# A change to a kernel

A Trainium2 kernel in raw Bass for eight cores. Each change is traced through the code before it is run; then its result is given, and at the end why.

## The inputs

From the reference program:

~~~python
kernel_name = 'mk_seq_postln_d2_jaxref_1024_2daa23'
~~~

The reference program's inputs, by name, type and shape, before any split over the cores:

~~~text
L0_attn_x: float32 [4, 4096, 1024]
L0_attn_ln1_g: float32 [1024]
L0_attn_ln1_b: float32 [1024]
L0_attn_Wq: float32 [1024, 1024]
L0_attn_Wkv: float32 [1024, 128]
L0_attn_Wo: float32 [1024, 1024]
L0_attn_ln2_g: float32 [1024]
L0_attn_ln2_b: float32 [1024]
L0_ffn_gate_W: float32 [8, 1024]
L0_ffn_gate_b: float32 [8]
L0_ffn_wi_W: float32 [4096, 1024]
L0_ffn_wi_b: float32 [4096]
L0_ffn_wo_W: float32 [1024, 4096]
L0_ffn_wo_b: float32 [1024]
L0_ffn_lora_A: float32 [8, 4, 1024]
L0_ffn_lora_B: float32 [8, 4096, 4]
L1_attn_W_Q: float32 [1024, 1024]
L1_attn_W_K: float32 [1024, 1024]
L1_attn_W_V: float32 [1024, 1024]
L1_attn_W_Kp: float32 [1024, 1024]
L1_attn_W_O: float32 [1024, 1024]
L1_attn_ln_gamma: float32 [1024]
L1_attn_ln_beta: float32 [1024]
L1_ffn_router_weight: float32 [8, 1024]
L1_ffn_router_bias: float32 [8]
L1_ffn_gate_up_proj: float32 [8, 4096, 1024]
L1_ffn_gate_up_proj_bias: float32 [8, 4096]
L1_ffn_down_proj: float32 [8, 1024, 2048]
L1_ffn_down_proj_bias: float32 [8, 1024]
~~~

## The kernel

This version passes the check below. Parts that the changes do not touch are left out, as marked.

~~~python
import numpy as np
from contextlib import ExitStack
import concourse.bass as bass
import concourse.mybir as mybir
from concourse.bass_utils import run_bass_kernel_spmd
F32 = mybir.dt.float32
BF16 = mybir.dt.bfloat16
U32 = mybir.dt.uint32
I32 = mybir.dt.int32
AF = mybir.ActivationFunctionType
OP = mybir.AluOpType
AX = mybir.AxisListType.X
D = 1024
S = 4096
HALF = 2048
NT = 16
NKT = 32
NH = 16
DH = 64
KC = 32
NP = KC // 2
FF = 4096
NE = 8
EPS = 1e-5
NB = 39
NP12 = 12
BIG = 1.0e6
TOK = HALF + 128
X3_ORDER = (0, 1, 2, 4, 5, 6, 7, 8, 9, 10, 11, 3, 12, 13, 14, 15)
SEMS = [
    "const_dve", "const_pool", "dma_rflag", "dve_chain", "act_chain",
    "dma_lnc", "dma_bc", "dma_wq", "dma_wkv", "dma_wo",
    "dma_own0", "dma_own1", "dma_own2", "dma_own3", "dma_oth0", "dma_oth1",
    "gr_var", "gr_rstd", "bound_sq", "bound_root", "vv_set", "xn_ready", "xn_tr", "xnT_ready", "q_mm", "q_evac", "k_mm", "v_mm", "k_evac", "v_evac",
    "sq_ready", "sq_mm", "max_ready", "max_tr", "bound_neg", "bound_bc", "bound_ready",
    "qk_done", "exp_done", "pv_done", "o_evac", "oa_ready",
    "wo_mm", "wo_evac", "x1_ready",
    "dma_wi0", "dma_wi1", "dma_fo0", "dma_fo1", "x1_tr", "x1T_ready", "glog_mm", "rsel_ready", "rsel_tr",
    "rselT_ready", "wi_mm", "relu_done", "fo_used", "fo_mm", "y_evac", "x2_ready", "masks_set",
    "dma_w1a", "dma_w1b", "c_piece", "c_mm", "c_evac", "c_sq", "c_rnorm", "c_unit", "c_m", "c_nt", "c_rsum",
    "x3_ready", "dma_x3b", "dma_dump", "x3_tr", "x3T_ready", "rlog_mm", "lsub_ready", "rexp_done",
    "sel_ready", "pre_mm", "comb_ready", "pairs_ready", "dma_list", "rows_ready", "dma_slots", "slots_split",
    "slots_tr", "slots_ready", "comb_tr", "combT_ready", "bias_mm", "yi_ready", "dma_yi", "dma_dnb",
    "consts_ready", "dma_fill", "dma_rt",
    "dma_xg0", "dma_xg1", "xg_tr", "xgT_ready", "gu_mm", "g_evac", "sig_done", "u_evac", "act_ready",
    "bsel_ready", "dn0_mm", "dn_piece", "osb_ready", "dma_y", "dma_yt0", "dma_yt1", "dma_bw", "dma_bs", "dma_rb", "dma_rw", "dma_cast",
    "out_ready", "dma_out0", "dma_out1", "zero_ready",
] + [f"dma_w{i}" for i in range(NP12)]
class Chain:
    def __init__(self, eng, sem):
        self.e, self.sem, self.n = eng, sem, 0
    def tick(self, ins):
        ins.then_inc(self.sem, 1)
        self.n += 1
    def wait(self):
        self.e.wait_ge(self.sem, self.n)
def build_nc():
    nc = bass.Bass("TRN2", target_bir_lowering=False)
    io = {}
    def din(name, shape, dt=F32):
        io[name] = nc.dram_tensor(name, shape, dt, kind="ExternalInput").ap()
    din("xb", [S, D])
    din("rowflag", [128, 1])
    din("lnv", [6, D]); din("lnc", [128, 16])
    din("wq", [128, 8 * D]); din("wkv", [128, 8 * 128]); din("wo", [128, 8 * D])
# ... lines 66 to 73 left out
    io["out"] = nc.dram_tensor("out", [HALF, D], F32, kind="ExternalOutput").ap()
    wbf = nc.dram_tensor("wbf", [NE * NP12 * 128, 4096], BF16, kind="Internal").ap()
    x3b = nc.dram_tensor("x3b", [TOK, D], BF16, kind="Internal").ap()
    yacc = nc.dram_tensor("yacc", [TOK, D], F32, kind="Internal").ap()
    lists = nc.dram_tensor("lists", [NE * HALF, 2], F32, kind="Internal").ap()
    with ExitStack() as STK:
        def sb(name, shape, dt, stack=STK):
            return stack.enter_context(nc.sbuf_tensor(name, shape, dt))
        resid = sb("resid", [128, NT * D], F32)
        idf = sb("idf", [128, 128], F32)
        idb = sb("idb", [128, 128], BF16)
        ones = sb("ones", [128, 128], F32)
        ones_bf = sb("ones_bf", [1, 512], BF16)
        cvals = sb("cvals", [128, 4], F32)
        rflag = sb("rflag", [128, 1], F32)
        stat = sb("stat", [128, 32], F32)
        lnt = sb("lnt", [128, D], F32)
        nwt = sb("nwt", [128, 4], F32)
        tril8 = sb("tril8", [128, 64], F32)
        stg1 = sb("stg1", [8, D], F32)
        with ExitStack() as P1:
            pA = [P1.enter_context(nc.psum_tensor(f"pA{i}", [128, 512], F32)) for i in range(2)]
            pP = P1.enter_context(nc.psum_tensor("pP", [128, 512], F32))
            pR = pP[:, 256:512].bitcast(BF16)
            pY = [P1.enter_context(nc.psum_tensor(f"pY{i}", [128, 512], F32)) for i in range(4)]
            with ExitStack() as P5:
                pC = P5.enter_context(nc.psum_tensor("pC", [128, 512], F32))
            pCb = P1.enter_context(nc.psum_tensor("pCb", [128, 1024], BF16))
        with ExitStack() as P0:
            pX = [P0.enter_context(nc.psum_tensor(f"pX{i}", [128, 1024], BF16)) for i in range(2)]
            pq = [P0.enter_context(nc.psum_tensor(f"pq{i}", [128, 512], F32)) for i in range(2)]
            pk = P0.enter_context(nc.psum_tensor("pk", [128, 512], F32))
            pv = P0.enter_context(nc.psum_tensor("pv", [128, 512], F32))
            psq = P0.enter_context(nc.psum_tensor("psq", [128, 512], F32))
            pbd = P0.enter_context(nc.psum_tensor("pbd", [128, 512], F32))
        with ExitStack() as P4:
            pQ = [P4.enter_context(nc.psum_tensor(f"pQ{i}", [128, 1024], F32)) for i in range(2)]
            pO = P4.enter_context(nc.psum_tensor("pO", [128, 1024], F32))
            pS = P4.enter_context(nc.psum_tensor("pS", [128, 1024], F32))
        with ExitStack() as P2:
            pG = [P2.enter_context(nc.psum_tensor(f"pG{i}", [128, 512], F32)) for i in range(2)]
            pU = [P2.enter_context(nc.psum_tensor(f"pU{i}", [128, 512], F32)) for i in range(2)]
            pD0 = P2.enter_context(nc.psum_tensor("pD0", [128, 1024], F32))
            with ExitStack() as P3:
                pD1 = P3.enter_context(nc.psum_tensor("pD1", [128, 1024], F32))
            pT = P2.enter_context(nc.psum_tensor("pT", [128, 2048], BF16))
            pD = [pD0, pD1]
        s = {n: STK.enter_context(nc.semaphore(n)) for n in SEMS}
# ... lines 122 to 124 left out
            def a(name, shape, dt):
                return sb(name, shape, dt, SA)
# ... lines 127 to 152 left out
        with ExitStack() as SB:
            def b(name, shape, dt):
                return sb(name, shape, dt, SB)
# ... lines 156 to 176 left out
            tf = [b(f"tfC{i}", [128, 256], F32) for i in range(3)]
            fb = [b(f"fbC{i}", [128, 256], BF16) for i in range(3)]
            rnm = b("rnmC", [128, 256], F32)
            Vt = b("VtC", [32, D], BF16)
            Vk = b("VkC", [128, D], BF16)
            Vj = b("VjC", [128, 2 * 512], BF16)
            NTc = b("NTC", [128, 8 * 256], BF16)
            Mp = b("MpC", [128, 2 * 1024], BF16)
            Pu = b("PuC", [128, 1024], BF16)
            PT = b("PTC", [128, 1024], BF16)
            Zt = b("ZtC", [32, D], BF16)
            ZT = b("ZTC", [128, 256], BF16)
            msk = b("mskC", [32, D], BF16)
            Ek = b("EkC", [32, 128], BF16)
            Ej = b("EjC", [32, 8 * 128], BF16)
            blkd = b("blkdC", [128, 128], F32)
            smx = b("smxC", [128, 16], F32)
        zm = Mp[:, :].bitcast(F32)
        sq = Pu[:, 0:512].bitcast(F32)
        with ExitStack() as SD:
            def d(name, shape, dt):
                return sb(name, shape, dt, SD)
            xg = [d(f"xg{i}", [128, 2 * D], BF16) for i in range(2)]
            xgT = [d(f"xgT{i}", [128, 8 * 256], BF16) for i in range(2)]
            with ExitStack() as SX:
                combT = sb("combT", [8, NT * 128], F32, SX)
            actT = d("actT", [128, 16 * 256], BF16)
            wE = d("wE", [128, NP12 * 4096], BF16)
            rwT_sb = d("rwT_sb", [128, 8 * NE], BF16)
            rb_sb = d("rb_sb", [1, NE], F32)
            tri = d("tri", [128, 128], BF16)
            onesb = d("onesb", [128, 128], BF16)
            cf = d("cf", [128, 256], F32)
            Lg = d("Lg", [128, 128], F32)
            rank = d("rank", [128, 128], F32)
            sel = d("sel", [128, 128], F32)
            selb = d("selb", [128, 128], BF16)
# ... lines 214 to 240 left out
        x3T = [wE[:, 11 * 4096 + D * i:11 * 4096 + D * (i + 1)] for i in range(2)]
# ... lines 242 to 247 left out
        def sp_program(e):
# ... lines 249 to 264 left out
            e.dma_start(out=bbc2[:], in_=io["lnv"][3:4, :].broadcast_to([128, D])).then_inc(s["dma_bc"], 16)
            e.wait_ge(s["zero_ready"], 1)
            e.dma_start(out=yacc[HALF:TOK, :], in_=lnt[:, :]).then_inc(s["dma_dump"], 16)
            e.dma_start(out=x3b[HALF:TOK, :], in_=lnt[:, 0:512].bitcast(BF16)).then_inc(s["dma_dump"], 16)
            e.dma_start(out=stg1[0:8, 0:D], in_=io["dnb"][:, :]).then_inc(s["dma_dnb"], 16)
            e.wait_ge(s["x1_ready"], NT)
            e.dma_start(out=gb_sb[:], in_=io["gbv"][:, :]).then_inc(s["dma_bs"], 16)
            e.dma_start(out=wib_sb[:], in_=io["wib"][:, :]).then_inc(s["dma_bs"], 16)
            e.dma_start(out=gbcC[:], in_=io["lnv"][4:5, :].broadcast_to([128, D])).then_inc(s["dma_bc"], 16)
            e.dma_start(out=bbcC[:], in_=io["lnv"][5:6, :].broadcast_to([128, D])).then_inc(s["dma_bc"], 16)
            e.wait_ge(s["c_evac"], 46)
            e.wait_ge(s["x3_ready"], 12)
            e.dma_start(out=rb_sb[:], in_=io["rbv"][:, :]).then_inc(s["dma_rb"], 16)
            e.dma_start(out=gub_sb[:], in_=io["gub"][:, :]).then_inc(s["dma_rt"], 16)
            e.wait_ge(s["zero_ready"], 2)
            e.dma_start(out=lists[:, :].rearrange("(r c) two -> r (c two)", c=128), in_=Gs
                        ).then_inc(s["dma_fill"], 16)
# ... lines 282 to 286 left out
            def load_y(t):
                if t >= 2:
                    e.wait_ge(s["out_ready"], t - 1)
                e.dma_start(out=ytile[t % 2], in_=yacc[t * 128:(t + 1) * 128, :]
                            ).then_inc(s[f"dma_yt{t % 2}"], 16)
            for t in range(2):
                load_y(t)
            for t in range(NT):
                e.wait_ge(s["out_ready"], t + 1)
                e.dma_start(out=io["out"][t * 128:(t + 1) * 128, :],
                            in_=outb[:, (t % 2) * D:(t % 2 + 1) * D]).then_inc(s[f"dma_out{t % 2}"], 16)
# ... lines 298 to 301 left out
        def pool_program(e):
# ... lines 303 to 346 left out
            def load_wi(gid):
                if gid >= 2:
                    e.wait_ge(s["wi_mm"], 4 * (gid - 1))
                e.dma_start(out=wibuf[:, (gid % 2) * 4096:(gid % 2 + 1) * 4096],
                            in_=io["wiT"][gid % 8, :, :]).then_inc(s[f"dma_wi{gid % 2}"], 16)
            def load_fo(fid):
                if fid >= 2:
                    e.wait_ge(s["fo_used"], fid - 1)
                e.dma_start(out=wobuf[:, (fid % 2) * 4096:(fid % 2 + 1) * 4096],
                            in_=io["woT"][fid % 8, :, :]).then_inc(s[f"dma_fo{fid % 2}"], 16)
            def load_w1(k):
                if k >= 2:
                    e.wait_ge(s["c_piece"], k - 1)
                e.dma_start(out=w1r[:, (k % 2) * 2048:(k % 2 + 1) * 2048], in_=io["w1"][k, :, :]
                            ).then_inc(s["dma_w1b" if k % 2 else "dma_w1a"], 16)
# ... lines 362 to 383 left out
            def pairs_of_keys(pr):
                e.wait_ge(s["c_unit"], 3)
                if pr >= 2:
                    e.wait_ge(s["c_mm"], 6 + 8 * (pr // 2 - 1) + 6)
                e.tensor_tensor(out=Mp[:, (pr % 2) * 1024:(pr % 2 + 1) * 1024].rearrange("p (j k) -> p j k", k=32),
                                in0=fb[1][:, pr * 32:(pr + 1) * 32].unsqueeze(2).broadcast_to([128, 32, 32]),
                                in1=fb[2][:, pr * 32:(pr + 1) * 32].unsqueeze(1).broadcast_to([128, 32, 32]),
                                op=OP.mult).then_inc(s["c_m"], 1)
            def window():
                yield
                for k in range(16):
                    if k + 2 < 20:
                        load_w1(k + 2)
                    if k == 3:
                        e.wait_ge(s["c_evac"], 2)
                        e.tensor_mul(sq, tf[0][:], tf[0][:]).then_inc(s["c_sq"], 1)
                    yield
                for i in range(3):
                    e.wait_ge(s["c_rnorm"], i + 1)
                    e.tensor_mul(fb[i][:], tf[i][:], rnm[:]).then_inc(s["c_unit"], 1)
                    if i < 2:
                        e.wait_ge(s["c_evac"], 3 + i)
                        e.wait_ge(s["c_mm"], 2 + i)
                        e.tensor_mul(sq, tf[i + 1][:], tf[i + 1][:]).then_inc(s["c_sq"], 1)
# ... lines 408 to 488 left out
            def gather_x(bk):
                if bk >= 2:
                    e.wait_ge(s["xg_tr"], bk - 1)
                for h in range(2):
                    e.indirect_dma_start(out=xg[bk % 2][:, h * D:(h + 1) * D], out_offset=None, in_=x3b[:, :],
                                         in_offset=bass.IndirectOffsetOnAxis(
                                             ap=toku[:, 2 * bk + h:2 * bk + h + 1], axis=0)
                                         ).then_inc(s[f"dma_xg{bk % 2}"], 16)
            def load_piece(bk, i):
                e.wait_ge(s[f"dma_w{i}"], 16 * (bk + 1))
                e.indirect_dma_start(out=wE[:, i * 4096:(i + 1) * 4096], out_offset=None, in_=wbf[:, :],
                                     in_offset=bass.IndirectOffsetOnAxis(
                                         ap=widx[:, bk * NP12 + i:bk * NP12 + i + 1], axis=0),
                                     bounds_check=piece_end, oob_is_err=False
                                     ).then_inc(s[f"dma_w{i}"], 16)
            def add_half(bk, h):
                k = 2 * bk + h
                e.wait_ge(s["osb_ready"], k + 1)
                if k > 0:
                    e.wait_ge(s["dma_y"], 16 * k)
                e.indirect_dma_start(out=yacc[:, :],
                                     out_offset=bass.IndirectOffsetOnAxis(ap=toku[:, k:k + 1], axis=0),
                                     in_=osb[bk % 2][:, h * D:(h + 1) * D], in_offset=None,
                                     compute_op=OP.add).then_inc(s["dma_y"], 16)
# ... lines 513 to 534 left out
            def transpose_x(gr, c8):
                i = gr * 8 + c8
                if c8 == 0:
                    e.wait_ge(s["xn_ready"], 4 * gr + 4)
                if i >= 2:
                    e.wait_ge(s["xnT_ready"], i - 1)
                for tt in range(4):
                    o = tt * D + c8 * 128
                    mm = e.transpose(pX[i % 2][:, tt * 128:(tt + 1) * 128], xnb[:, o:o + 128], idb[:])
                mm.then_inc(s["xn_tr"], 1)
            def sum_squares(n):
                e.wait_ge(s["sq_ready"], n + 1)
                for tt in range(4):
                    mm = e.matmul(psq[:, n * 8 + tt * 2:n * 8 + tt * 2 + 2],
                                  q2[:, (n % 2) * 512 + tt * 128:(n % 2) * 512 + (tt + 1) * 128], blk[:, 0:2],
                                  start=True, stop=True, skip_group_check=True)
                mm.then_inc(s["sq_mm"], 1)
# ... lines 552 to 600 left out
            def scores(x):
                if x >= 2:
                    e.wait_ge(s["exp_done"], x - 1)
                pair, kc = x // KC, x % KC
                for hh in range(2):
                    mm = e.matmul(pQ[x % 2][:, hh * 512:(hh + 1) * 512],
                                  kT[hh * 64:(hh + 1) * 64, kc * 128:(kc + 1) * 128],
                                  qT[hh * 64:(hh + 1) * 64, pair * 512:(pair + 1) * 512], start=True, stop=True,
                                  skip_group_check=True, tile_position=(hh * 64, 0))
                mm.then_inc(s["qk_done"], 1)
            def values(x):
                pair, kc = x // KC, x % KC
                e.wait_ge(s["exp_done"], x + 1)
                if kc == 0 and pair > 0:
                    e.wait_ge(s["o_evac"], pair)
                for hh in range(2):
                    o = kc * 192 + (64 if hh == 0 else 0)
                    mm = e.matmul(pO[:, hh * 512:(hh + 1) * 512], vv[:, o:o + 128],
                                  pTs[:, (x % 3) * 1024 + hh * 512:(x % 3) * 1024 + (hh + 1) * 512],
                                  start=(kc == 0), stop=(kc == KC - 1), skip_group_check=True)
                mm.then_inc(s["pv_done"], 1)
# ... lines 622 to 657 left out
            def transpose_x1(n, piece):
                k = 8 * n + piece
                if piece < 2 and n > 0:
                    e.wait_ge(s["relu_done"], 32 * n)
                if k >= 2:
                    e.wait_ge(s["x1T_ready"], k - 1)
                o = (4 * n + piece // 2) * D + (piece % 2) * 512
                for c4 in range(4):
                    mm = e.transpose(pA[piece % 2][:, c4 * 128:(c4 + 1) * 128],
                                     resid[:, o + c4 * 128:o + (c4 + 1) * 128], idf[:])
                mm.then_inc(s["x1_tr"], 1)
# ... lines 669 to 685 left out
            def transpose_rsel(n):
                e.wait_ge(s["rsel_ready"], n + 1)
                for tl in range(4):
                    mm = e.transpose(pR[:, tl * 128:(tl + 1) * 128], rsel[:, tl * 128:(tl + 1) * 128], idb[:])
                mm.then_inc(s["rsel_tr"], 1)
            def proj_piece(k):
                e.wait_ge(s["dma_w1b" if k % 2 else "dma_w1a"], 16 * (k // 2 + 1))
# ... lines 693 to 888 left out
            def transpose_slots(bk):
                e.wait_ge(s[f"dma_xg{bk % 2}"], 32 * (bk // 2 + 1))
                if bk == 0:
                    e.wait_ge(s["yi_ready"], NT)
                elif bk >= 2:
                    e.wait_ge(s["osb_ready"], 2 * (bk - 1))
                for h in range(2):
                    for c8 in range(8):
                        mm = e.transpose(pT[:, h * D + c8 * 128:h * D + (c8 + 1) * 128],
                                         xg[bk % 2][:, h * D + c8 * 128:h * D + (c8 + 1) * 128], idb[:])
                mm.then_inc(s["xg_tr"], 1)
# ... lines 900 to 945 left out
        def act_program(e):
            ch = Chain(e, s["act_chain"])
            def copy_xT(gr, c8):
                i = gr * 8 + c8
                e.wait_ge(s["xn_tr"], i + 1)
                if c8 == 0 and gr >= 2:
                    e.wait_ge(s["v_mm"], gr - 1)
                e.activation(out=xnT[gr % 2][:, c8 * 512:(c8 + 1) * 512], in_=pX[i % 2][:, 0:512], func=AF.Identity,
                             scale=lnc[:, c8:c8 + 1], bias=lnc[:, 8 + c8:9 + c8]).then_inc(s["xnT_ready"], 1)
            def group_root(gr):
                o = (gr % 2) * 8
                e.wait_ge(s["gr_var"], gr + 1)
                ch.tick(e.activation(out=rs4[:, o + 4:o + 8], in_=rs4[:, o:o + 4], func=AF.Ln))
                ch.wait()
                e.activation(out=rs4[:, o:o + 4], in_=rs4[:, o + 4:o + 8], func=AF.Exp, scale=-0.5
                             ).then_inc(s["gr_rstd"], 1)
# ... lines 962 to 966 left out
            for gr in range(8):
                for c8 in range(8):
# ... lines 969 to 972 left out
                    if gr < 4:
                        n = gr * 8 + c8
                        e.wait_ge(s["q_mm"], n + 1)
                        e.copy(out=qT[:, n * 512:(n + 1) * 512], in_=pq[n % 2][:, 0:512]).then_inc(s["q_evac"], 1)
                e.wait_ge(s["k_mm"], gr + 1)
                e.copy(out=kT[:, gr * 512:(gr + 1) * 512], in_=pk[:, 0:512]).then_inc(s["k_evac"], 1)
                e.wait_ge(s["v_mm"], gr + 1)
                e.copy(out=vv[:, gr * 4 * 192:(gr + 1) * 4 * 192].rearrange("p (k c) -> p k c", c=192)[:, :, 64:128],
# ... lines 981 to 983 left out
            ch.wait()
            e.activation(out=sc1[0:1, 7:8], in_=sc1[0:1, 6:7], func=AF.Exp, scale=0.5).then_inc(s["bound_root"], 1)
            e.wait_ge(s["bound_ready"], 1)
            for x in range(4 * 8 * KC):
# ... lines 988 to 990 left out
                e.activation(out=pTs[:, (x % 3) * 1024:(x % 3 + 1) * 1024], in_=pQ[x % 2][:, 0:1024], func=AF.Exp,
                             bias=cbias[:, 0:1], scale=0.125).then_inc(s["exp_done"], 1)
            def copy_x1(n, piece):
                e.wait_ge(s["x1_tr"], 8 * n + piece + 1)
                e.copy(out=x1T[:, (piece % 2) * 2048:(piece % 2 + 1) * 2048].rearrange("p (c x) -> p c x", x=512)
                       [:, :, (piece // 2) * 128:(piece // 2 + 1) * 128],
                       in_=pA[piece % 2][:, 0:512].rearrange("p (c x) -> p c x", x=128)).then_inc(s["x1T_ready"], 1)
            def copy_rsel(n):
                e.wait_ge(s["rsel_tr"], n + 1)
                e.copy(out=rselT[:, 0:512], in_=pR[:, 0:512]).then_inc(s["rselT_ready"], 1)
            def window():
                e.wait_ge(s["c_mm"], 1)
                e.copy(out=xTl[:], in_=pC[:, 0:256]).then_inc(s["c_evac"], 1)
                yield
                for i in range(3):
                    for pc in range(4):
                        if pc == 3:
                            e.wait_ge(s["c_piece"], 4 * i + 4)
                            e.copy(out=tf[i][:], in_=pC[:, 0:256]).then_inc(s["c_evac"], 1)
                        yield
                for pc in range(4):
                    if pc % 2 == 1:
                        e.wait_ge(s["c_piece"], 13 + pc)
                        e.copy(out=Vt[:, (pc // 2) * 512:(pc // 2 + 1) * 512], in_=pC[0:32, 0:512]
                               ).then_inc(s["c_evac"], 1)
                    yield
                for i in range(3):
                    e.wait_ge(s["c_mm"], 2 + i)
                    if i > 0:
                        e.wait_ge(s["c_unit"], i)
                    e.activation(out=rnm[:], in_=pC[:, 0:256], func=AF.Ln).then_inc(s["c_evac"], 1)
                    e.wait_ge(s["c_evac"], 7 + i)
                    ch.tick(e.activation(out=rnm[:], in_=rnm[:], func=AF.Exp, scale=0.5))
                    ch.wait()
                    ch.tick(e.activation(out=rnm[:], in_=rnm[:], func=AF.Ln, bias=cvals[:, 2:3], scale=1.0))
                    ch.wait()
                    e.activation(out=rnm[:], in_=rnm[:], func=AF.Exp, scale=-1.0).then_inc(s["c_rnorm"], 1)
                    yield
                for h in range(2):
                    e.wait_ge(s["c_mm"], 5 + h)
                    e.copy(out=Vk[:, h * 512:(h + 1) * 512], in_=pC[:, 0:512]).then_inc(s["c_evac"], 1)
                    yield
                for g in range(4):
                    for k in range(4):
                        n = 4 * g + k
                        e.wait_ge(s["c_mm"], 6 + 8 * g + k + 1)
                        if n >= 2:
                            e.wait_ge(s["c_nt"], n - 1)
                        e.copy(out=Vj[:, (n % 2) * 512:(n % 2 + 1) * 512], in_=pC[:, 0:512]).then_inc(s["c_evac"], 1)
                        yield
                    for half in range(2):
                        e.wait_ge(s["c_mm"], 6 + 8 * g + 5 + half)
                        e.activation(out=Pu[:, half * 512:(half + 1) * 512], in_=pC[:, 0:512], func=AF.Exp, scale=0.125,
                                     accum_out=smx[:, half * 4 + g:half * 4 + g + 1]).then_inc(s["c_evac"], 1)
                        if half == 1:
                            e.wait_ge(s["c_evac"], 11 + 8 * g + 6)
                            ch.tick(e.activation(out=smx[:, 8 + g:9 + g], in_=smx[:, g:g + 1], func=AF.Ln,
                                                 bias=smx[:, 4 + g:5 + g], scale=1.0))
# ... lines 1049 to 1052 left out
                    e.wait_ge(s["c_mm"], 6 + 8 * g + 7)
                    e.copy(out=PT[:, 0:1024], in_=pCb[:, 0:1024]).then_inc(s["c_evac"], 1)
                    yield
                    e.wait_ge(s["c_mm"], 6 + 8 * g + 8)
                    e.wait_ge(s["c_rsum"], g + 1)
                    for hh in range(4):
                        cp = e.mul(out=Zt[0:32, (4 * g + hh) * 64:(4 * g + hh + 1) * 64],
                                   in_=pC[hh * 32:(hh + 1) * 32, hh * 64:(hh + 1) * 64],
                                   mul=smx[hh * 32:(hh + 1) * 32, 12 + g:13 + g])
                    cp.then_inc(s["c_evac"], 1)
                    yield
                e.wait_ge(s["c_mm"], 39)
                e.copy(out=ZT[:], in_=pCb[:, 0:256]).then_inc(s["c_evac"], 1)
                yield
                for pc in range(4):
                    if pc % 2 == 1:
                        e.wait_ge(s["c_piece"], 17 + pc)
                        e.wait_ge(s["dma_rflag"], 16)
                        e.mul(out=zm[96:128, (pc // 2) * 512:(pc // 2 + 1) * 512], in_=pC[96:128, 0:512],
                              mul=rflag[96:128, 0:1]).then_inc(s["c_evac"], 1)
                    yield
            for piece in range(8):
                copy_x1(0, piece)
            copy_rsel(0)
            win = window()
            for n in range(4):
                for p in range(32):
                    e.wait_ge(s["wi_mm"], 32 * n + p + 1)
                    if p == 0 and n > 0:
                        e.wait_ge(s["fo_mm"], 2 * n)
                    if p == 0 and n == 0:
                        e.wait_ge(s["dma_bs"], 32)
                    e.activation(out=interT[:, p * 512:(p + 1) * 512], in_=pA[p % 2][:, 0:512],
                                 func=AF.Relu, bias=wib_sb[:, p:p + 1]).then_inc(s["relu_done"], 1)
                    if n > 0 and p >= 4:
                        next(win, None)
                if n < 3:
                    for piece in range(8):
                        copy_x1(n + 1, piece)
                    copy_rsel(n + 1)
            for t in range(NT):
                e.wait_ge(s["x3_tr"], t + 1)
                if t >= 2:
                    e.wait_ge(s["rlog_mm"], t - 1)
                e.copy(out=x3T[t % 2], in_=pD[t % 2][:, 0:D]).then_inc(s["x3T_ready"], 1)
            e.wait_ge(s["lsub_ready"], 1)
            e.activation(out=exl[:], in_=exl[:], func=AF.Exp).then_inc(s["rexp_done"], 1)
            for i in range(2):
                e.wait_ge(s["comb_tr"], i + 1)
                e.copy(out=combT[0:8, i * D:(i + 1) * D], in_=pD[i][0:8, 0:D]).then_inc(s["combT_ready"], 1)
            def copy_slots(bk):
                e.wait_ge(s["xg_tr"], bk + 1)
                for h in range(2):
                    e.copy(out=xgT[bk % 2][:, :].rearrange("p (c r) -> p c r", r=256)[:, :, h * 128:(h + 1) * 128],
                           in_=pT[:, h * D:(h + 1) * D].rearrange("p (c r) -> p c r", r=128)
                           ).then_inc(s["xgT_ready"], 1)
            def weigh(bk, h):
                k = 2 * bk + h
                if h == 0:
                    e.wait_ge(s["dn0_mm"], bk + 1)
                else:
                    e.wait_ge(s["dn_piece"], 4 * bk + 4)
                if bk >= 2:
                    e.wait_ge(s["dma_y"], 16 * (k - 3))
                e.mul(out=osb[bk % 2][:, h * D:(h + 1) * D], in_=pD[h][:, 0:D], mul=slw[:, k:k + 1]
                      ).then_inc(s["osb_ready"], 1)
            copy_slots(0)
            e.wait_ge(s["dma_yi"], 16 * NT)
            for bk in range(NB):
                for g in range(8):
# ... lines 1123 to 1135 left out
                    e.activation(out=sg[:, so:so + 512], in_=r7[:, so:so + 512], func=AF.Sigmoid, scale=-1.702,
                                 bias=1.702 * 7.0).then_inc(s["sig_done"], 1)
                    if g == 3 and bk + 1 < NB:
                        copy_slots(bk + 1)
                weigh(bk, 0)
                weigh(bk, 1)
        def dve_program(e):
            ch = Chain(e, s["dve_chain"])
            def layernorm(src, dst, slot, done, gain=None, bias=None):
                so = 16 * slot
                var, y = stat[:, so + 15:so + 16], nwt[:, 2 * slot:2 * slot + 1]
# ... lines 1147 to 1162 left out
                    ch.tick(e.tensor_scalar(out=h, in0=h, scalar1=-0.5, scalar2=1.5, op0=OP.mult, op1=OP.add))
                    ch.wait()
                    ch.tick(e.tensor_mul(y, y, h))
                    ch.wait()
                out = dst if gain is None else lnt[:, 0:D]
                ins = e.tensor_scalar(out=out, in0=src, scalar1=stat[:, so + 12:so + 13],
                                      scalar2=y, op0=OP.subtract, op1=OP.mult)
                if gain is not None:
                    ch.tick(ins)
                    ch.wait()
                    ch.tick(e.tensor_mul(lnt[:, 0:D], lnt[:, 0:D], gain))
                    ch.wait()
                    ins = e.tensor_add(dst, lnt[:, 0:D], bias)
                if done is None:
                    ch.tick(ins)
                    ch.wait()
                else:
                    ins.then_inc(s[done], 1)
            e.memset(lnt[:, 0:D], 0.0).then_inc(s["zero_ready"], 1)
            e.memset(ones[:], 1.0)
            e.memset(ones_bf[:], 1.0)
            e.memset(cvals[:, 0:1], 7.0)
            e.memset(cvals[:, 2:3], 1e-7)
            e.memset(cvals[:, 1:2], 1.702 * 7.0).then_inc(s["const_dve"], 1)
            e.memset(blk[:], 0.0)
            ch.tick(e.memset(vv[:], 1.0))
            ch.wait()
            e.memset(blk[0:64, 0:1], 1.0)
            e.memset(blk[64:128, 1:2], 1.0).then_inc(s["vv_set"], 1)
            def group_tile(gr, tt):
                if gr < 4:
                    return resid[:, (gr * 4 + tt) * D:(gr * 4 + tt + 1) * D]
                return xst[:, ((gr % 2) * 4 + tt) * D:((gr % 2) * 4 + tt + 1) * D]
            def group_stats(gr):
                if gr < 4:
                    e.wait_ge(s[f"dma_own{gr}"], 16)
                else:
# ... lines 1200 to 1213 left out
            def group_apply(gr):
                e.wait_ge(s["gr_rstd"], gr + 1)
                if gr > 0:
                    e.wait_ge(s["xn_tr"], 8 * gr)
                for tt in range(4):
                    o = (gr % 2) * 64 + tt * 16
                    e.tensor_scalar(out=xnb[:, tt * D:(tt + 1) * D], in0=group_tile(gr, tt),
                                    scalar1=sta[:, o + 12:o + 13],
                                    scalar2=rs4[:, (gr % 2) * 8 + tt:(gr % 2) * 8 + tt + 1],
                                    op0=OP.subtract, op1=OP.mult).then_inc(s["xn_ready"], 1)
            group_stats(0)
            for gr in range(8):
# ... lines 1226 to 1258 left out
            def post_attention(m):
                e.wait_ge(s["wo_mm"], m + 1)
                if m == 0:
                    e.wait_ge(s["dma_bc"], 32)
                    e.wait_ge(s["dma_dump"], 32)
                layernorm(pS[:, 0:D], sqs[:, 0:D], (m + 1) % 2, "wo_evac", gbc2[:, 0:D], bbc2[:, 0:D])
                e.wait_ge(s["wo_evac"], m + 1)
                ch.tick(e.tensor_add(sqs[:, 0:D], sqs[:, 0:D], resid[:, m * D:(m + 1) * D]))
                ch.wait()
                layernorm(sqs[:, 0:D], resid[:, m * D:(m + 1) * D], m % 2, "x1_ready")
# ... lines 1269 to 1274 left out
            e.wait_ge(s["x1_ready"], NT)
            def add_y(n, half):
                e.wait_ge(s["fo_mm"], 2 * n + half + 1)
                for tl in range(4):
                    o = (4 * n + tl) * D + half * 512
                    e.tensor_add(resid[:, o:o + 512], pY[tl][:, 0:512], resid[:, o:o + 512]).then_inc(s["y_evac"], 1)
            def choose(n):
                e.wait_ge(s["glog_mm"], n + 1)
                if n == 0:
                    e.wait_ge(s["const_pool"], 6)
                ch.tick(e.tensor_copy(out=rkl[:], in_=pP[:, 0:32]))
                ch.wait()
                l3 = rkl[:].rearrange("p (t x) -> p t x", x=NE)
                a4 = rkA[:].rearrange("p (t x y) -> p t x y", x=NE, y=NE)
                b4 = rkB[:].rearrange("p (t x y) -> p t x y", x=NE, y=NE)
                e.tensor_tensor(out=a4, in0=l3.unsqueeze(2).broadcast_to([128, 4, NE, NE]),
                                in1=l3.unsqueeze(3).broadcast_to([128, 4, NE, NE]), op=OP.is_gt)
                ch.tick(e.tensor_tensor(out=b4, in0=l3.unsqueeze(2).broadcast_to([128, 4, NE, NE]),
                                        in1=l3.unsqueeze(3).broadcast_to([128, 4, NE, NE]), op=OP.is_equal))
                ch.wait()
                ch.tick(e.tensor_tensor(out=b4, in0=b4, in1=tril8[:].rearrange("p (x y) -> p x y", y=NE).unsqueeze(1)
                                        .broadcast_to([128, 4, NE, NE]), op=OP.mult))
                ch.wait()
                ch.tick(e.tensor_add(rkA[:], rkA[:], rkB[:]))
                ch.wait()
                ch.tick(e.tensor_reduce(rkm[:].rearrange("p (t x) -> p t x", x=NE), a4, axis=AX, op=OP.add))
                ch.wait()
                ch.tick(e.tensor_scalar(out=rkm[:], in0=rkm[:], scalar1=0.5, scalar2=None, op0=OP.is_lt))
                ch.wait()
                if n > 0:
                    e.wait_ge(s["rsel_tr"], n)
                for tl in range(4):
                    ins = e.tensor_tensor(
                        out=rsel[:, tl * 128:(tl + 1) * 128].rearrange("p (k x r) -> p k x r", x=NE, r=4),
                        in0=pP[:, 64 + tl * 32:96 + tl * 32].rearrange("p (x r) -> p x r", r=4).unsqueeze(1)
                        .broadcast_to([128, 4, NE, 4]),
                        in1=rkm[:, tl * NE:(tl + 1) * NE].unsqueeze(1).unsqueeze(3).broadcast_to([128, 4, NE, 4]),
                        op=OP.mult)
                ins.then_inc(s["rsel_ready"], 1)
            x2_n = [0]
            def norm_x2(t):
                e.wait_ge(s["y_evac"], 8 * (t // 4) + 8)
                layernorm(resid[:, t * D:(t + 1) * D], resid[:, t * D:(t + 1) * D], t % 2, "x2_ready")
                x2_n[0] += 1
                e.wait_ge(s["x2_ready"], x2_n[0])
            def norm_x3(t, src):
                layernorm(src, Pf[:, 0:D], t % 2, None, gbcC[:, 0:D], bbcC[:, 0:D])
                ch.tick(e.tensor_add(Pf[:, 0:D], Pf[:, 0:D], resid[:, t * D:(t + 1) * D]))
                ch.wait()
                layernorm(Pf[:, 0:D], resid[:, t * D:(t + 1) * D], t % 2, "x3_ready")
            choose(0)
            e.wait_ge(s["dma_bc"], 64)
            x3_n = 0
            for n in range(4):
                add_y(n, 0)
                if n < 3:
                    choose(n + 1)
                add_y(n, 1)
                if n == 3:
                    e.wait_ge(s["c_evac"], 46)
                    e.wait_ge(s["x3_ready"], x3_n)
                    ch.tick(e.tensor_copy(out=Pf[:, 0:D], in_=resid[:, 3 * D:4 * D]))
                    ch.wait()
                    ch.tick(e.tensor_add(Pf[96:128, 0:D], Pf[96:128, 0:D], zm[96:128, 0:D]))
                    ch.wait()
                    norm_x3(3, Pf[:, 0:D])
                    x3_n += 1
                for t in ((3, 0, 1, 2) if n == 0 else range(4 * n, 4 * n + 4)):
                    norm_x2(t)
                    if t != 3:
                        if x3_n > 0:
                            e.wait_ge(s["x3_ready"], x3_n)
                        norm_x3(t, resid[:, t * D:(t + 1) * D])
                        x3_n += 1
            e.wait_ge(s["x3_ready"], NT)
            e.wait_ge(s["const_pool"], 8)
            ch.tick(e.tensor_copy(out=cf[:, 0:224], in_=ci[:, 0:224]))
            e.wait_ge(s["dma_rt"], 16)
            gub3 = gub_sb[:, :].rearrange("p (x j) -> p x j", j=32)
            e.tensor_scalar(out=gub3[:, :, 0:16], in0=gub3[:, :, 0:16], scalar1=-1.0, scalar2=7.0,
                            op0=OP.mult, op1=OP.add)
            e.tensor_scalar_add(gub3[:, :, 16:32], gub3[:, :, 16:32], 1.0).then_inc(s["consts_ready"], 1)
            e.wait_ge(s["consts_ready"], 1)
            c_off, c_tok, c_rk, c_256 = cf[:, 0:8], cf[:, 8:24], cf[:, 24:28], cf[:, 28:36]
            c_blk, c_exp, c_p, c_pc, c_dump = (cf[:, 36:36 + NB], cf[:, 75:83], cf[:, 83:84], cf[:, 84:96],
                                               cf[:, 96:224])
            gs3 = Gs.rearrange("p (c two) -> p c two", two=2)
            e.tensor_copy(out=gs3[:, :, 0:1], in_=c_dump.unsqueeze(2))
            e.memset(gs3[:, :, 1:2], 0.0).then_inc(s["zero_ready"], 1)
            def te(x):
                return x.rearrange("p (t x) -> p t x", x=NE)
            def tee(x):
                return x.rearrange("p (t x y) -> p t x y", x=NE, y=NE)
            def tre(x):
                return x.rearrange("p (t r x) -> p t r x", r=4, x=NE)
            e.wait_ge(s["rlog_mm"], NT)
            ch.tick(e.tensor_copy(out=Lg[:], in_=pG[0][:, 0:128]))
            ch.wait()
# ... lines 1373 to 1520 left out
            def select_bias(bk):
                if bk >= 2:
                    e.wait_ge(s["g_evac"], 8 * (bk - 1))
                b3 = bt.rearrange("p (j x) -> p j x", x=NE)
                ch.tick(e.tensor_tensor(out=b3, in0=gub_sb[:, :].rearrange("p (x j) -> p j x", j=32),
                                        in1=oh[:, bk * NE:(bk + 1) * NE].unsqueeze(1).broadcast_to([128, 32, NE]),
                                        op=OP.mult))
                ch.wait()
                e.tensor_reduce(bsel[bk % 2][:], b3, axis=AX, op=OP.add).then_inc(s["bsel_ready"], 1)
            select_bias(0)
            e.wait_ge(s["dma_yi"], 16 * NT)
# ... lines 1532 to 1559 left out
                layernorm(ytile[t % 2], outb[:, (t % 2) * D:(t % 2 + 1) * D], t % 2, "out_ready")
# ... lines 1561 to 1567 left out
_NC_CACHE = {}
def host_prep(inputs):
    def f32(x):
        return np.ascontiguousarray(np.asarray(x), dtype=np.float32)
# ... lines 1572 to 1575 left out
    def ktile(w):
        K, N = w.shape
        return np.ascontiguousarray(
            w.reshape(K // 128, 128, N).transpose(1, 0, 2).reshape(128, -1))
# ... lines 1580 to 1652 left out
~~~

## The check

Each version is built for the chip and then run in the instruction-level simulator with its race detector on. The run must end, and the outputs must be finite and agree with the reference within bounds. A version can fail by a data race, a semaphore race, a deadlock, NaN or inf, wrong values, a read of memory that it has not written, or a refusal by the build. The simulator fills memory that was never written with NaN and refuses most reads of bytes that still belong to an earlier tile.

## Change 1, to the kernel above

~~~diff
--- before.py
+++ after.py
@@ -44,7 +44,7 @@
     "consts_ready", "dma_fill", "dma_rt",
     "dma_xg0", "dma_xg1", "xg_tr", "xgT_ready", "gu_mm", "g_evac", "sig_done", "u_evac", "act_ready",
     "bsel_ready", "dn0_mm", "dn_piece", "osb_ready", "dma_y", "dma_yt0", "dma_yt1", "dma_bw", "dma_bs", "dma_rb", "dma_rw", "dma_cast",
-    "out_ready", "dma_out0", "dma_out1", "zero_ready",
+    "x2_root", "x2_app", "x3_root", "out_ready", "dma_out0", "dma_out1", "zero_ready",
 ] + [f"dma_w{i}" for i in range(NP12)]
 class Chain:
     def __init__(self, eng, sem):
@@ -89,6 +89,8 @@
         stat = sb("stat", [128, 32], F32)
         lnt = sb("lnt", [128, D], F32)
         nwt = sb("nwt", [128, 4], F32)
+        st4 = sb("st4", [128, 64], F32)
+        nq = sb("nq", [128, 64], F32)
         tril8 = sb("tril8", [128, 64], F32)
         stg1 = sb("stg1", [8, D], F32)
         with ExitStack() as P1:
@@ -192,6 +194,7 @@
             blkd = b("blkdC", [128, 128], F32)
             smx = b("smxC", [128, 16], F32)
         zm = Mp[:, :].bitcast(F32)
+        lx = [Pf[:, 0:D], x1T[:, 0:2048].bitcast(F32), x1T[:, 2048:4096].bitcast(F32), lnt[:, 0:D]]
         sq = Pu[:, 0:512].bitcast(F32)
         with ExitStack() as SD:
             def d(name, shape, dt):
@@ -1090,11 +1093,27 @@
                     for piece in range(8):
                         copy_x1(n + 1, piece)
                     copy_rsel(n + 1)
-            for t in range(NT):
-                e.wait_ge(s["x3_tr"], t + 1)
-                if t >= 2:
-                    e.wait_ge(s["rlog_mm"], t - 1)
-                e.copy(out=x3T[t % 2], in_=pD[t % 2][:, 0:D]).then_inc(s["x3T_ready"], 1)
+            def copy_x3(i):
+                e.wait_ge(s["x3_tr"], i + 1)
+                if i >= 2:
+                    e.wait_ge(s["rlog_mm"], i - 1)
+                e.copy(out=x3T[i % 2], in_=pD[i % 2][:, 0:D]).then_inc(s["x3T_ready"], 1)
+            for i in range(3):
+                copy_x3(i)
+            e.wait_ge(s["x2_root"], 1)
+            for tt in range(4):
+                x2 = resid[:, (12 + tt) * D:(13 + tt) * D]
+                e.activation(out=x2, in_=x2, func=AF.Identity, scale=nq[:, 4 + tt:5 + tt], bias=nq[:, 12 + tt:13 + tt]
+                             ).then_inc(s["x2_app"], 1)
+            for i in range(3, 12):
+                copy_x3(i)
+            e.wait_ge(s["x3_root"], 1)
+            for tt in range(4):
+                e.activation(out=resid[:, (12 + tt) * D:(13 + tt) * D], in_=lx[tt], func=AF.Identity,
+                             scale=nq[:, 20 + tt:21 + tt], bias=nq[:, 24 + tt:25 + tt]).then_inc(s["x3_ready"], 1)
+                if tt > 0:
+                    copy_x3(11 + tt)
+            copy_x3(15)
             e.wait_ge(s["lsub_ready"], 1)
             e.activation(out=exl[:], in_=exl[:], func=AF.Exp).then_inc(s["rexp_done"], 1)
             for i in range(2):
@@ -1178,6 +1197,32 @@
                     ch.wait()
                 else:
                     ins.then_inc(s[done], 1)
+            def means(col):
+                s3 = st4[:, :].rearrange("p (t k) -> p t k", k=16)
+                for tt in range(4):
+                    ch.tick(e.bn_aggr(st4[:, tt * 16 + 12:tt * 16 + 14], st4[:, tt * 16:tt * 16 + 12]))
+                ch.wait()
+                ch.tick(e.tensor_scalar_add(nq[:, col:col + 4].unsqueeze(2), s3[:, :, 13:14], EPS))
+                ch.wait()
+            def roots(var, y, h):
+                ch.tick(e.tensor_scalar(out=y.bitcast(I32), in0=var.bitcast(I32), scalar1=1, scalar2=None,
+                                        op0=OP.arith_shift_right))
+                ch.wait()
+                ch.tick(e.tensor_scalar(out=y.bitcast(I32), in0=y.bitcast(I32), scalar1=-1.0, scalar2=1597463007.0,
+                                        op0=OP.mult, op1=OP.add))
+                ch.tick(e.tensor_scalar_mul(var, var, -0.5))
+                ch.wait()
+                for _ in range(3):
+                    ch.tick(e.tensor_mul(h, var, y))
+                    ch.wait()
+                    ch.tick(e.tensor_mul(h, h, y))
+                    ch.wait()
+                    ch.tick(e.scalar_tensor_tensor(out=y, in0=h, scalar=1.5, in1=y, op0=OP.add, op1=OP.mult))
+                    ch.wait()
+            def minus_mean(r, nb):
+                s3 = st4[:, :].rearrange("p (t k) -> p t k", k=16)
+                return e.scalar_tensor_tensor(out=nb.unsqueeze(2), in0=s3[:, :, 12:13], scalar=-1.0, in1=r.unsqueeze(2),
+                                              op0=OP.mult, op1=OP.mult)
             e.memset(lnt[:, 0:D], 0.0).then_inc(s["zero_ready"], 1)
             e.memset(ones[:], 1.0)
             e.memset(ones_bf[:], 1.0)
@@ -1325,20 +1370,10 @@
             choose(0)
             e.wait_ge(s["dma_bc"], 64)
             x3_n = 0
-            for n in range(4):
+            for n in range(3):
                 add_y(n, 0)
-                if n < 3:
-                    choose(n + 1)
+                choose(n + 1)
                 add_y(n, 1)
-                if n == 3:
-                    e.wait_ge(s["c_evac"], 46)
-                    e.wait_ge(s["x3_ready"], x3_n)
-                    ch.tick(e.tensor_copy(out=Pf[:, 0:D], in_=resid[:, 3 * D:4 * D]))
-                    ch.wait()
-                    ch.tick(e.tensor_add(Pf[96:128, 0:D], Pf[96:128, 0:D], zm[96:128, 0:D]))
-                    ch.wait()
-                    norm_x3(3, Pf[:, 0:D])
-                    x3_n += 1
                 for t in ((3, 0, 1, 2) if n == 0 else range(4 * n, 4 * n + 4)):
                     norm_x2(t)
                     if t != 3:
@@ -1346,6 +1381,47 @@
                             e.wait_ge(s["x3_ready"], x3_n)
                         norm_x3(t, resid[:, t * D:(t + 1) * D])
                         x3_n += 1
+            e.wait_ge(s["c_evac"], 46)
+            e.wait_ge(s["x3_ready"], x3_n)
+            ch.tick(e.tensor_copy(out=Pf[:, 0:D], in_=resid[:, 3 * D:4 * D]))
+            ch.wait()
+            ch.tick(e.tensor_add(Pf[96:128, 0:D], Pf[96:128, 0:D], zm[96:128, 0:D]))
+            ch.wait()
+            norm_x3(3, Pf[:, 0:D])
+            for half in range(2):
+                add_y(3, half)
+                e.wait_ge(s["y_evac"], 28 + 4 * half)
+                for tt in range(4):
+                    o = (12 + tt) * D + half * 512
+                    ch.tick(e.bn_stats(st4[:, tt * 16 + 6 * half:tt * 16 + 6 * half + 6], resid[:, o:o + 512]))
+            ch.wait()
+            means(0)
+            roots(nq[:, 0:4], nq[:, 4:8], nq[:, 8:12])
+            minus_mean(nq[:, 4:8], nq[:, 12:16]).then_inc(s["x2_root"], 1)
+            s3 = st4[:, :].rearrange("p (t k) -> p t k", k=16)
+            ch.tick(e.tensor_mul(nq[:, 0:4], nq[:, 4:8], nq[:, 4:8]))
+            ch.wait()
+            ch.tick(e.tensor_mul(nq[:, 0:4].unsqueeze(2), nq[:, 0:4].unsqueeze(2), s3[:, :, 13:14]))
+            ch.wait()
+            ch.tick(e.tensor_scalar_add(nq[:, 0:4], nq[:, 0:4], EPS))
+            ch.wait()
+            roots(nq[:, 0:4], nq[:, 16:20], nq[:, 8:12])
+            for tt in range(4):
+                x2 = resid[:, (12 + tt) * D:(13 + tt) * D]
+                e.wait_ge(s["x2_app"], tt + 1)
+                ch.tick(e.scalar_tensor_tensor(out=lx[tt], in0=x2, scalar=nq[:, 16 + tt:17 + tt], in1=gbcC[:, 0:D],
+                                               op0=OP.mult, op1=OP.mult))
+                ch.wait()
+                ch.tick(e.tensor_add(lx[tt], lx[tt], x2))
+                ch.wait()
+                ch.tick(e.tensor_add(lx[tt], lx[tt], bbcC[:, 0:D]))
+                ch.wait()
+                e.bn_stats(st4[:, tt * 16:tt * 16 + 6], lx[tt][:, 0:512])
+                ch.tick(e.bn_stats(st4[:, tt * 16 + 6:tt * 16 + 12], lx[tt][:, 512:1024]))
+            ch.wait()
+            means(0)
+            roots(nq[:, 0:4], nq[:, 20:24], nq[:, 8:12])
+            minus_mean(nq[:, 20:24], nq[:, 24:28]).then_inc(s["x3_root"], 1)
             e.wait_ge(s["x3_ready"], NT)
             e.wait_ge(s["const_pool"], 8)
             ch.tick(e.tensor_copy(out=cf[:, 0:224], in_=ci[:, 0:224]))
~~~

### Trace

1. The hunks, in order.
- SEMS gains `x2_root`, `x2_app`, `x3_root`.
- `st4` and `nq`, each [128, 64] F32, add 512 bytes per partition.
- `lx` names four [128, 1024] F32 areas: `Pf`, the two halves of `x1T`, and `lnt`.
- ACT: the copy loop is split into 0..2, four in-place applies on `resid` tiles 12..15, copies 3..11, then four x3 writes with copies 12..15 among them.
- DVE: helpers `means`, `roots`, `minus_mean` appear. The n loop shrinks to 3 trips.
- DVE: tile 3 moves ahead of `add_y(3, ...)`, and tiles 12..15 are normalised as a batch.

2. Space. The growth is 512 bytes. The buffer lists at 156-176 and 214-240 are left out, so no total can be formed.

3. Shapes and operands. `x1T[:, 0:2048].bitcast(F32)` gives 1024 elements, because `x1T` is in 2-byte elements; `copy_x1` shows it to be 4096 wide. `st4` viewed as (t, 16) gives `s3[:, :, 13:14]` of [128, 4, 1], which matches `nq[...].unsqueeze(2)`. Two `bn_stats` of 512 fill columns 0..11, and `bn_aggr` writes 12..13. The ACT scale and bias are [128, 1] SBUF operands with Identity, as the Trainium skill's ScalarE page allows. Everything starts at partition 0, so no quadrants differ between DVE inputs.

4. Arithmetic. `roots` seeds y as 1597463007 minus the bits of var shifted right by one. Per the VectorE page integers go through fp32, exact only below 2^24; that costs the seed some low bits and Newton removes the error. `var` becomes -0.5 var, h = -0.5 var y y, and y = (h + 1.5) y: the correct step, three times. `nq[:, 12:16]` is -mean times r, so Identity gives (x - mean) r. For the second norm, x2 has mean about 0 and variance var r r, which the code forms before adding EPS. Then lx = x2 r' gain + x2 + bias, the old `norm_x3` sum. The last norm is again scale and bias. The formula agrees.

5. DVE order inside the batch. Can a later instruction read stale bytes? The page warns that the pipeline flush does not make a same-engine read-after-write safe. In `roots` each dependent step has `ch.wait()`. The pair writing y and var is ticked and followed by one wait before h. `means` waits after the aggregates and again after the add. The first `bn_stats` of a tt is unticked, but a ticked one follows and `ch.wait()` covers that later tick on a strictly FIFO engine. For half 0, `e.wait_ge(s["y_evac"], 28 + 4 * half)` needs 24 + 4 = 28, and half 1 needs 32. Both match eight increments per n.

6. Does `nq` change under ACT? After `x2_root`, ACT reads columns 4:8 and 12:16. DVE then writes 0:4, 16:20, 8:12 and later 20:28. No column is shared. `st4` column 12 is rewritten by the second `means` only after many chain waits beyond the first `minus_mean`.

7. WAR on the four areas.
- `Pf`: `norm_x3(3)` ends with an untracked-by-chain read that increments `x3_ready`. No `x3_ready` wait precedes the new write of `lx[0]`, but later ticks are waited on the same FIFO queue before it.
- `lnt`: its last read in `norm_x3(3)` is ticked and waited, since `done` is None.
- `x1T`: PE reads it for wi of n=3 before fo of n=3. `add_y(3, half)` waits `fo_mm` 7 and 8, and MATMULs complete in program order, so DVE writes come after.

8. Do `lx` bytes meet the later set of buffers? SD lies over SB. By the printed sizes `xg`, `xgT`, `actT` take 24 KiB and `wE` 96 KiB, so `x3T` sits at 112..116 KiB past the base, with the small routing tables above 120 KiB. The old code already had `Pf`, `gbcC`, `bbcC` live beside `x3T`. The place of `x1T` is in left-out lines. It precedes the roughly 31 KiB printed tail, and `load_piece` and `gather_x`, which refill `wE` and fill `xg`, use indices that follow the routing. No printed line shows an overlap in time.

9. Count `x3_ready`. Tiles 0, 1, 2, 4..11 give 11 on DVE, and tile 3 gives 12. ACT adds 13..16 only after `x3_root`, which DVE posts after all twelve, so the two incrementers are ordered. Reads by position follow `X3_ORDER`: position 11 is tile 3, and position 12 is tile 12.

10. Does moving tile 3 stall? DVE waits `c_evac` 46 before `add_y(3, 0)`. ACT window yields: 1+12+4+3+2+32+1+4 = 59, taking one yield per `next(win)` for each printed step and assuming one in the half loop. ACT offers 28 slots per n for n = 1..3, so step 59 falls at n=3, p=6. Evacuations are 11 + 32 + 3 = 46. That comes before relu finishes for n=3, hence before fo of n=3, and needs no `y_evac` of n=3 by printed ACT lines. PE's part is left out.

11. `x3_ready` 12 now comes earlier, before `add_y(3)`. SP then loads `rb_sb` and `gub_sb` after `c_evac` 46 and `x3_ready` 12, possibly while fo of n=3 runs. `rb_sb` sits just above 120 KiB. The window tail, including `zm`, is finished: the `zm` read precedes the twelfth increment. The FF buffers `interT` and `wobuf` are declared before that tail, so they lie lower unless the hidden list exceeds 120 KiB. The FF sizes that appear in use sum to about 100 KiB, and `gub_sb`'s place is unprinted, so this closes only as likely.

12. PE banks. `pD0` covers the banks of `pY[1]` and `pY[2]`; `pD1` covers `pY[3]` and `pC`. Position 0's transposes must therefore follow `add_y(3, 1)`. The wait is in left-out PE lines. `x3_ready` 1 alone never gave that order in the old code, where tiles 0..2 finish at n=0, so another gate stands there. If that gate were `x3_ready` 12, the move would open it; nothing printed says so.

13. ACT deadlock, by hand.
- Copies 0..2 need tiles already ready.
- DVE reaches `x2_root` without needing them: its waits are `fo_mm` and `y_evac`. DVE's tt wait on `x2_app` is met by the four applies.
- Copies 3..11 need `x3_ready` up to 12 and `rlog_mm` up to 10, whose x3T copies came earlier.
- At tt=1, copy 12 needs tile 12, written at tt=0, and `rlog_mm` 11, fed by copy 10.
- At tt=3, copy 14 follows tile 14. Copy 15 is last. No cycle appears.

14. In-place x2 against x3: DVE reads x2 of tile tt after `x2_app` tt+1, and ACT overwrites it only after `x3_root`. Consumers downstream count `x3_ready`, and the final DVE wait for NT stands.

15. Weighing: no printed line yields a fault. The riskiest new access is DVE writing `lx[1]` and `lx[2]` into `x1T`, closed by `e.wait_ge(s["fo_mm"], 2 * n + half + 1)` inside `add_y(3, 1)`. Remaining doubt lies in the unseen PE gate on the `pD` banks and in the earlier SP loads, either of which would show as a data race. The forecast is a pass.

Verdict before the run: it passes the check (chance of passing: 72 in 100).

### Result

The version passed the check. It also gave the right result on a Trainium2 chip.

## Why change 1 passed

A near version read memory that it had not written, or went out of bounds:

~~~text
RuntimeError: Attempt to read data for sbuf tensor NTC (id: 77) accessed memory that's potentially conflicting with
  - wE (line 81, 
~~~

From that version to this one:

~~~diff
--- before.py
+++ after.py
@@ -195,5 +195,5 @@
             smx = b("smxC", [128, 16], F32)
         zm = Mp[:, :].bitcast(F32)
-        lx = [Pf[:, 0:D], x1T[:, 0:2048].bitcast(F32), x1T[:, 2048:4096].bitcast(F32), NTc[:, 0:2048].bitcast(F32)]
+        lx = [Pf[:, 0:D], x1T[:, 0:2048].bitcast(F32), x1T[:, 2048:4096].bitcast(F32), lnt[:, 0:D]]
         sq = Pu[:, 0:512].bitcast(F32)
         with ExitStack() as SD:
~~~

The weakest place is where the batched sums live. `copy_x3` writes `x3T`, a slice of `wE`, while DVE builds `lx[tt]` and ACT later reads it. ACT runs copies 0..2 before the x2 applies, so `x2_app` orders them before the writes of `lx`, and it runs copies 3..11 before it waits for `x3_root`. No semaphore keeps copies 3..11 off `lx`, so only addresses can.

In the passing version `lx[3]` is `lnt[:, 0:D]`, allocated on `STK` with the buffers that live throughout. Its last read in `norm_x3(3)` is ticked and waited. `fo_mm` 8 precedes the `x1T` writes.

The near version put `lx[3]` in `NTc[:, 0:2048].bitcast(F32)`, and the message reports a read of `NTC` in bytes that conflict with `wE`. From the `SD` base, `xg`, `xgT` and `actT` fill 24 KiB. `x3T` starts 88 KiB into `wE`, so it lies at 112 to 116 KiB. The message reports the overlap of `NTC` with `wE`. That `x3T` is the slice of `wE` concerned is likely but not shown, because the place of `NTC` depends on left-out allocations. The rule, from the check and its message, is that most reads of bytes that still belong to another tensor are refused.

The rest holds: DVE gives twelve `x3_ready`, ACT four after `x3_root`.

The trace in hindsight. The forecast was right. Step 3 is false where it says that everything starts at partition 0: the moved `e.tensor_add(Pf[96:128, 0:D], Pf[96:128, 0:D], zm[96:128, 0:D])` starts at partition 96. Both its inputs start in the same quadrant, so the step's conclusion stands. Step 8 asked the deciding question and placed `x3T` at 112..116 KiB, but tested mainly `x1T`; it did not say that `lx[3]` is safe because `lnt` sits on `STK`, and step 7 closed only its timing. Recounted: 59 yields, 46 evacuations, 24 KiB before `wE`, a tail of about 31 KiB, and twelve plus four `x3_ready` all stand. Steps 2, 8, 10, 11 and 12 rested on left-out lines: the place of `x1T`, the life of `Pf` beside `x3T`, the half loop's yields, the place of `gub_sb`, and PE's gate on the `pD` banks. The pass settles the doubts of steps 11 and 12 for the simulator's check, and the chip run gave the right result.

To carry over. When a change borrows an old buffer as scratch late in a kernel whose allocation scopes overlay each other, compute which later tensor covers its bytes and whether that tensor is already being written; a buffer of the outermost scope avoids that overlay.
